# A change to a kernel

A Trainium2 kernel in Tile for eight cores. Each change is traced through the code before it is run; then its result is given, and at the end why.

## The inputs

From the reference program:

~~~python
kernel_name = 'mk_flamingo_gated_d1_seqx_r2_74310a'
~~~

The reference program's inputs, by name, type and shape, before any split over the cores:

~~~text
x: bfloat16 [16, 512, 512]
ctx_1024: bfloat16 [16, 512, 512]
g_xattn: bfloat16 [1]
g_ffn: bfloat16 [1]
L0_ffn_w1: bfloat16 [2048, 512]
L0_ffn_b1: bfloat16 [2048]
L0_ffn_w2: bfloat16 [512, 2048]
L0_ffn_b2: bfloat16 [512]
~~~

## The kernel

This version passes the check below.

~~~python
import concourse.bass as bass
import concourse.tile as tile
from concourse import mybir
from concourse.libnrt import PhysicalAddress, get_dma_mask_from_physical, logical_to_physical_core_id
from concourse.masks import make_identity
F32 = mybir.dt.float32
BF = mybir.dt.bfloat16
F16 = mybir.dt.float16
U16 = mybir.dt.uint16
ALU = mybir.AluOpType
ACTF = mybir.ActivationFunctionType
GROUP8 = [list(range(8))]
SC = 2.0**116
FLOOR = 2.0**-6
EDGE = 16.0 * 1.0325
NT = 8
L_LO, L_HI = 1e-20, 1e20
def input_shard_spec():
    ax = ("core_a", "core_b", "hbm")
    return {
        "L0_ffn_w1": (ax, None),
        "L0_ffn_w2": (None, ax),
    }
def kernel(tc: tile.TileContext, ins: dict, outs: list) -> None:
    nc = tc.nc
    x_d, c_d = ins["x"], ins["ctx_1024"]
    w1_d, b1_d, w2_d, b2_d = ins["L0_ffn_w1"], ins["L0_ffn_b1"], ins["L0_ffn_w2"], ins["L0_ffn_b2"]
    out_d = outs[0]
    from contextlib import ExitStack
    with ExitStack() as st:
        cp = st.enter_context(tc.sbuf_pool(name="const", bufs=1))
        wk = st.enter_context(tc.sbuf_pool(name="work", bufs=2))
        ps = st.enter_context(tc.psum_pool(name="ps", bufs=1))
        xb = cp.tile([128, NT, 512], BF, name="xb")
        cb = cp.tile([128, NT, 512], BF, name="cb")
        w1n = cp.tile([128, 2, 512], BF, name="w1n")
        w2n = cp.tile([128, 4, 256], BF, name="w2n")
        gn = cp.tile([128, 2], BF, name="gn")
        b1n = cp.tile([16, 128], BF, name="b1n")
        b2n = cp.tile([128, 512], BF, name="b2n")
        pida = nc.scalar.partition_id()
        xa = x_d[bass.ds(pida * 2, 1)].rearrange("b (i p) d -> p (b i) d", p=128)
        ca = c_d[bass.ds(pida * 2, 1)].rearrange("b (i p) d -> p (b i) d", p=128)
        nc.sync.dma_start(out=w1n[:], in_=w1_d.rearrange("(h p) d -> p h d", p=128))
        nc.scalar.dma_start(out=xb[:, 0:1], in_=xa[:, 0:1])
        nc.scalar.dma_start(out=cb[:, 0:2], in_=ca[:, 0:2])
        nc.scalar.dma_start(out=xb[:, 1:2], in_=xa[:, 1:2])
        pid = nc.sync.partition_id()
        xv = x_d[bass.ds(pid * 2, 2)].rearrange("b (i p) d -> p (b i) d", p=128)
        cv = c_d[bass.ds(pid * 2, 2)].rearrange("b (i p) d -> p (b i) d", p=128)
        nc.sync.dma_start(out=gn[:, 0:1], in_=ins["g_xattn"][:].partition_broadcast(128))
        nc.sync.dma_start(out=gn[:, 1:2], in_=ins["g_ffn"][:].partition_broadcast(128))
        nc.sync.dma_start(out=cb[:, 2:3], in_=cv[:, 2:3])
        nc.sync.dma_start(out=w2n[:], in_=w2_d.rearrange("(c p) h -> p c h", p=128))
        nc.sync.dma_start(out=xb[:, 2:4], in_=xv[:, 2:4])
        nc.sync.dma_start(out=b1n[:], in_=b1_d.rearrange("(c p) -> c p", p=128))
        nc.sync.dma_start(out=cb[:, 3:5], in_=cv[:, 3:5])
        nc.sync.dma_start(out=b2n[:], in_=b2_d[:].partition_broadcast(128))
        nc.sync.dma_start(out=xb[:, 4:8], in_=xv[:, 4:8])
        nc.sync.dma_start(out=cb[:, 5:8], in_=cv[:, 5:8])
        w2m = cp.tile([128, 2, 512], BF, name="w2m")
        nc.vector.memset(w2m[:, 0], 1.0)
        mhalf = cp.tile([128, 1], F32, name="mhalf")
        nc.gpsimd.memset(mhalf[:], -0.5)
        ident = cp.tile([128, 128], BF, name="ident")
        make_identity(nc, ident[:])
        tri = cp.tile([128, 4, 128], BF, name="tri")
        nc.vector.memset(tri[:], 1.0)
        nc.gpsimd.affine_select(out=tri[:], in_=tri[:], compare_op=ALU.is_ge, fill=0.0, base=0,
                                pattern=[[0, 4], [1, 128]], channel_multiplier=-1)
        tg = cp.tile([128, 2], F32, name="tg")
        warm = cp.tile([128, 1], F32, name="warm")
        nc.scalar.activation(warm[:], mhalf[:], ACTF.Tanh)
        bq = cp.tile([128, 512], F16, name="bq")
        vv = cp.tile([128, NT, 16, 33], BF, name="vv")
        nc.vector.memset(vv[:, :, :, 32:33], 1.0)
        w1m = cp.tile([128, 4, 256], BF, name="w1m")
        w1a = cp.tile([128, 8, 4, 256], BF, name="w1a")
        w2a = cp.tile([128, 8, 2, 512], BF, name="w2a")
        b1s = cp.tile([128, 16], F32, name="b1s")
        w2t = cp.tile([128, 2, 512], BF, name="w2t")
        w2s = cp.tile([128, 1024], BF, name="w2s")
        w2g = cp.tile([128, 1024], BF, name="w2g")
        qT = cp.tile([128, 4, NT * 128], BF, name="qT")
        kT = cp.tile([128, 4, NT * 128], BF, name="kT")
        rv = [cp.tile([128, 7, 514 if t == 6 else 512], BF, name=f"rv{t}") for t in range(NT)]
        nc.vector.memset(rv[6][:, :, 512:514], 1.0)
        ob6 = cp.tile([128, 514], BF, name="ob6")
        ov = out_d.rearrange("(r b) (i p) d -> b i p r d", b=2, p=128)
        scale = 1.0 / 32.0**0.5
        V, G, A, P = nc.vector, nc.gpsimd, nc.scalar, nc.tensor
        rcs = cp.tile([128, NT, 16], F32, name="rcs")
        def keys(t):
            lo, hi = (t // 4) * 4, (t // 4) * 4 + 3
            return [j for j in (t - 1, t, t + 1) if lo <= j <= hi]
        live, done = {}, set()
        def once(f):
            def g(*a):
                k = (f.__name__,) + tuple(v for v in a if isinstance(v, int) or v in ("q", "f"))
                if k not in done:
                    done.add(k)
                    f(*a)
            return g
        def tp(src, tag="tp", bufs=1):
            t = ps.tile([128, 4, 128], BF, name=tag, bufs=bufs)
            for k, s in enumerate(src):
                P.transpose(t[:, k], s, ident[:])
            return t
        def cols(a):
            return [a[:, k * 128:(k + 1) * 128] for k in range(4)]
        @once
        def ln_stats(tag, t, src):
            s6 = wk.tile([128, 6], F32, name="s6" + tag)
            mv = wk.tile([128, 2], F32, name="mv" + tag)
            V.bn_stats(s6[:], src)
            V.bn_aggr(mv[:], s6[:])
            live["mv" + tag, t] = mv
        @once
        def ln_rstd(tag, t):
            rs = wk.tile([128, 1], F32, name="rs" + tag)
            G.tensor_scalar(rs[:], live["mv" + tag, t][:, 1:2], 1e-5, None, op0=ALU.add)
            G.tensor_tensor(rs[:], rs[:], mhalf[:], op=ALU.pow)
            live["rs" + tag, t] = rs
        @once
        def ln_apply(tag, t, src, eng=V):
            xh = wk.tile([128, 512], BF, name="xh" + tag)
            mv, rs = live.pop(("mv" + tag, t)), live.pop(("rs" + tag, t))
            eng.tensor_scalar(xh[:], src, mv[:, 0:1], rs[:], op0=ALU.subtract, op1=ALU.mult)
            live["xh" + tag, t] = xh
        @once
        def S(t, kc):
            js = keys(t)
            n = len(js)
            s = ps.tile([128, 4, 512], F32, name="s", bufs=1)
            for jj, j in enumerate(js):
                for hh in range(4):
                    P.matmul(s[:, hh, jj * 128:(jj + 1) * 128],
                             lhsT=kT[32 * hh:32 * hh + 32, kc, j * 128:(j + 1) * 128],
                             rhs=qT[32 * hh:32 * hh + 32, kc, t * 128:(t + 1) * 128],
                             start=True, stop=True, tile_position=(32 * hh, 0))
            p = wk.tile([128, 4, 3, 128], BF, name="p", bufs=4)
            live["p", t, kc] = p[:]
            A.activation(p[:, :, 0:n], s[:].rearrange("p h (j q) -> p h j q", j=4)[:, :, 0:n], ACTF.Exp, scale=scale)
        def S2(t, kc):
            js = keys(t)
            s = ps.tile([128, 4, 512], F32, name="s", bufs=1)
            for u in range(2):
                for jj, j in enumerate(js):
                    for hh in range(4):
                        c0 = (2 * u + jj) * 128
                        P.matmul(s[:, hh, c0:c0 + 128],
                                 lhsT=kT[32 * hh:32 * hh + 32, kc + u, j * 128:(j + 1) * 128],
                                 rhs=qT[32 * hh:32 * hh + 32, kc + u, t * 128:(t + 1) * 128],
                                 start=True, stop=True, tile_position=(32 * hh, 0))
            p = wk.tile([128, 4, 4, 128], BF, name="pp", bufs=2)
            live["p", t, kc], live["p", t, kc + 1] = p[:, :, 0:2], p[:, :, 2:4]
            A.activation(p[:].rearrange("p h j q -> p h (j q)"), s[:], ACTF.Exp, scale=scale)
        @once
        def mask(t, kc, part=2):
            js = keys(t)
            n = len(js)
            p = live["p", t, kc]
            if js[0] < t and part != 1:
                G.affine_select(out=p[:, :, 0], in_=p[:, :, 0], compare_op=ALU.is_ge, fill=0.0, base=0,
                                pattern=[[0, 4], [-1, 128]], channel_multiplier=1)
            if js[-1] > t and part != 0:
                G.affine_select(out=p[:, :, n - 1], in_=p[:, :, n - 1], compare_op=ALU.is_ge, fill=0.0, base=0,
                                pattern=[[0, 4], [1, 128]], channel_multiplier=-1)
        @once
        def AV(t, kc, tag="tp", bufs=1):
            js = keys(t)
            n = len(js)
            p = live.pop(("p", t, kc))
            av = ps.tile([128, 4, 33], F32, name=tag, bufs=bufs)
            for hh in range(4):
                for jj, j in enumerate(js):
                    P.matmul(av[:, hh], lhsT=p[:, hh, jj], rhs=vv[:, j, kc * 4 + hh], start=jj == 0, stop=jj == n - 1)
            live["av", t, kc] = av
        @once
        def rcp(t, kc):
            V.reciprocal(rcs[:, t, kc * 4:kc * 4 + 4], live["av", t, kc][:, :, 32])
        @once
        def evac(t, kc):
            if kc == 0:
                live["at", t] = wk.tile([128, 512], F32, name="att")
            V.scalar_tensor_tensor(live["at", t][:, kc * 128:(kc + 1) * 128].rearrange("p (h e) -> p h e", h=4),
                                   live.pop(("av", t, kc))[:, :, 0:32], tg[:, 0:1],
                                   rcs[:, t, kc * 4:kc * 4 + 4].unsqueeze(2).broadcast_to([128, 4, 32]),
                                   op0=ALU.mult, op1=ALU.mult)
        @once
        def resA(t, eng=G):
            x1 = live["x1", t] = wk.tile([128, 512], F32, name="x1", bufs=4)
            eng.tensor_tensor(x1[:, 0:384], live["at", t][:, 0:384], xb[:, t, 0:384], op=ALU.add)
        @once
        def resB(t):
            V.tensor_tensor(live["x1", t][:, 384:512], live.pop(("at", t))[:, 384:512], xb[:, t, 384:512], op=ALU.add)
        @once
        def F1(t, pc):
            hb = wk.tile([128, 4, 128], BF, name="hb", bufs=3)
            f = ps.tile([128, 4, 128], F32, name="f1", bufs=2)
            xT = live["xT", t]
            for c in range(4):
                hc = pc * 4 + c
                for k in range(4):
                    P.matmul(f[:, c], lhsT=w1a[:, hc // 2, k, (hc % 2) * 128:(hc % 2) * 128 + 128], rhs=xT[:, k],
                             start=k == 0, stop=k == 3)
            for c in range(4):
                A.activation(hb[:, c], f[:, c], ACTF.Relu, bias=b1s[:, pc * 4 + c:pc * 4 + c + 1], scale=SC)
            live["hb", t, pc] = hb
        @once
        def Q(t, pc, n):
            if pc == 0 and n == 0:
                live["hq", t] = wk.tile([128, 16, 128], BF, name="hq")
            b = live["hb", t, pc][:].rearrange("p a b -> p (a b)")
            q = live["hq", t][:, pc * 4:pc * 4 + 4].rearrange("p a b -> p (a b)")
            if n == 0:
                live["hg", t, pc] = wk.tile([128, 512], BF, name="hg")
            g = live["hg", t, pc][:]
            if n == 0:
                V.tensor_scalar(g, b, SC * FLOOR, EDGE, op0=ALU.max, op1=ALU.mult)
            elif n == 1:
                V.tensor_scalar(g.bitcast(U16), g.bitcast(U16), 0x7F80, 0x0040, op0=ALU.bitwise_and, op1=ALU.bitwise_or)
            elif n == 2:
                V.tensor_tensor(q, b, g, op=ALU.add)
            else:
                V.tensor_tensor(q, q, g, op=ALU.subtract)
                del live["hb", t, pc], live["hg", t, pc]
        @once
        def F2(t, pc):
            if pc == 0:
                live["f2", t] = ps.tile([128, 512], F32, name="f2", bufs=1)
            for hc in range(pc * 4, pc * 4 + 4):
                P.matmul(live["f2", t][:], lhsT=live["hq", t][:, hc], rhs=w2a[:, hc // 2, hc % 2],
                         start=hc == 0, stop=hc == 15)
        @once
        def o16(t):
            o = wk.tile([128, 512], F16, name="o16")
            V.tensor_tensor(o[:], live.pop(("f2", t))[:], bq[:], op=ALU.add)
            live["o", t] = o
        @once
        def fin(t, eng):
            ob = ob6 if t == 6 else wk.tile([128, 512], BF, name="ob", bufs=4)
            eng.scalar_tensor_tensor(ob[:, 0:512], live.pop(("o", t))[:], tg[:, 1:2], live.pop(("x1", t))[:],
                                     op0=ALU.mult, op1=ALU.add)
            live["ob", t] = ob
        def send(cc, t):
            xfer(cc, t, live.pop(("ob", t))[:], rv[t][:], 2 + t, slice(0, 512))
        def xfer(cc, t, src, dst_all, n_sem, sl):
            sem = cc.sems[n_sem]
            for arm in tc.SwitchCoreId([mybir.EngineType.Pool], n=256):
                rank = arm.logical % 8
                base = arm.logical - rank
                phys = [logical_to_physical_core_id(base + r, arm.node_id_4) % 128 for r in range(8)]
                me = int(arm) % 128
                if rank:
                    dst = PhysicalAddress.from_phys(phys[0], node_id=arm.node_id_4)
                    cc.remote_dma(dst_all[:, rank - 1], src, remote_sem=sem, pid=dst.pnc,
                                  routing_id=dst.rid, dma_engine_mask=get_dma_mask_from_physical(me, phys[0]))
                else:
                    n = sum(bin(get_dma_mask_from_physical(p, me)).count("1") for p in phys[1:])
                    cc.wait_inc(sem, n, acquire=[dst_all])
            b, i = t // 4, t % 4
            nc.sync.dma_start(out=ov[b, i, :, 0, sl], in_=src[:, 0:sl.stop - sl.start])
            nc.sync.dma_start(out=ov[b, i, :, 1:8, sl], in_=dst_all[:, :, 0:sl.stop - sl.start], cond=pid < 1, cond_hint=False)
        w2f = w2t[:].rearrange("p a b -> p (a b)")
        w2q = [
            lambda: V.tensor_scalar(w2s[:], w2f, SC, None, op0=ALU.mult),
            lambda: V.tensor_scalar(w2g[:].bitcast(U16), w2f.bitcast(U16), 0x7FFF, None, op0=ALU.bitwise_and),
            lambda: V.tensor_scalar(w2g[:], w2g[:], FLOOR, SC * EDGE, op0=ALU.max, op1=ALU.mult),
            lambda: V.tensor_scalar(w2g[:].bitcast(U16), w2g[:].bitcast(U16), 0x7F80, 0x0040,
                                    op0=ALU.bitwise_and, op1=ALU.bitwise_or),
            lambda: V.tensor_tensor(w2s[:], w2s[:], w2g[:], op=ALU.add),
            lambda: V.tensor_tensor(w2s[:], w2s[:], w2g[:], op=ALU.subtract),
            lambda: V.tensor_scalar(w2m[:].rearrange("p a b -> p (a b)"), w2s[:], 1.0 / SC, 1.0 / SC,
                                    op0=ALU.mult, op1=ALU.mult),
        ]
        def kcopy(t, p, eng):
            if eng is A:
                A.activation(kT[:, :, t * 128:(t + 1) * 128], p[:], ACTF.Copy)
            else:
                V.tensor_copy(kT[:, :, t * 128:(t + 1) * 128], p[:])
        def busy(n, tag="f1", bufs=2):
            t = ps.tile([128, 512], F32, name=tag, bufs=bufs)
            for _ in range(n):
                P.matmul(t[:], lhsT=w2m[:, 0, 0:128], rhs=w2m[:, 0], start=True, stop=True)
        @once
        def ktp(t, tag="tp", bufs=1):
            live["ktp", t] = tp(cols(cb[:, t]), tag, bufs)
        @once
        def kcp(t, eng):
            kcopy(t, live.pop(("ktp", t)), eng)
        @once
        def qtp(t, tag="tp", bufs=1):
            live["qtp", t] = tp(cols(live.pop(("xhq", t))[:]), tag, bufs)
        @once
        def qcp(t):
            V.tensor_copy(qT[:, :, t * 128:(t + 1) * 128], live.pop(("qtp", t))[:])
        @once
        def xtp(t, tag="tp", bufs=1):
            live["xtp", t] = tp(cols(live.pop(("xhf", t))[:]), tag, bufs)
        @once
        def xcp(t):
            live["xT", t] = wk.tile([128, 4, 128], BF, name="xT")
            V.tensor_copy(live["xT", t][:], live.pop(("xtp", t))[:])
        @once
        def vcopy(t, eng=V):
            eng.tensor_copy(vv[:, t, :, 0:32], cb[:, t].rearrange("p (h e) -> p h e", h=16))
        ET = mybir.EngineType
        with tc.collective(replica_groups=GROUP8, shared_outs=[w1a[:], w2a[:]] + [r[:] for r in rv], sems=3 + NT) as cc, \
                tc.manual_schedule(engines={ET.PE, ET.Activation, ET.DVE, ET.Pool}):
            busy(4, "f2", 1)
            pw = [tp(cols(w1n[:, h]), "f1", 2) for h in range(2)]
            busy(2, "f2", 1)
            ln_stats("q", 0, xb[:, 0])
            ln_rstd("q", 0)
            V.tensor_copy(w1m[:, :, 0:128], pw[0][:])
            A.activation(w1m[:, :, 128:256], pw[1][:], ACTF.Copy)
            n1 = cc.remote_dma_broadcast_einops(w1a[:].rearrange("p r k f -> p r (k f)"),
                                                w1m[:].rearrange("p k f -> p (k f)"),
                                                remote_sem=cc.sems[0], repeat="R p f -> S p R f")
            ktp(0, "f2")
            ktp(1, "f1", 2)
            kcp(0, A)
            ln_apply("q", 0, xb[:, 0])
            kcp(1, V)
            A.activation(tg[:], gn[:], ACTF.Tanh)
            vcopy(0, G)
            vcopy(1, G)
            busy(1)
            qtp(0)
            qcp(0)
            S2(0, 0)
            ln_stats("q", 1, xb[:, 1])
            ln_rstd("q", 1)
            vcopy(2, G)
            pw = [tp([w2n[:, k, h * 128:(h + 1) * 128] for k in range(4)], "f1", 2) for h in range(2)]
            b1p = ps.tile([128, 16], BF, name="f1", bufs=2)
            P.transpose(b1p[:], b1n[:], ident[0:16, 0:16])
            for h in range(2):
                V.tensor_copy(w2t[:, h].rearrange("p (k c) -> p k c", k=4), pw[h][:])
            V.tensor_scalar(b1s[:], b1p[:], SC, None, op0=ALU.mult)
            ln_apply("q", 1, xb[:, 1])
            mask(0, 0)
            mask(0, 1)
            busy(4, "f2", 1)
            S2(0, 2)
            w2q[0]()
            w2q[1]()
            w2q[2]()
            qtp(1, "f2")
            qcp(1)
            ktp(2, "f1", 2)
            kcp(2, V)
            AV(0, 0)
            AV(0, 1, "f2")
            rcp(0, 0)
            rcp(0, 1)
            evac(0, 0)
            evac(0, 1)
            mask(0, 2)
            pl = live["p", 0, 3][:, :, 1]
            V.tensor_tensor(pl, pl, tri[:], op=ALU.mult)
            x10 = wk.tile([128, 512], F32, name="x1", bufs=4)
            s60 = wk.tile([128, 2, 6], F32, name="s60", bufs=1)
            live["x1", 0] = x10
            def res_half(h):
                sl = slice(h * 256, h * 256 + 256)
                V.tensor_tensor(x10[:, sl], live["at", 0][:, sl], xb[:, 0, sl], op=ALU.add)
                V.bn_stats(s60[:, h], x10[:, sl])
            res_half(0)
            busy(2)
            S(1, 0)
            AV(0, 2, "f1", 2)
            AV(0, 3, "f1", 2)
            mask(1, 0)
            rcp(0, 2)
            rcp(0, 3)
            evac(0, 2)
            evac(0, 3)
            res_half(1)
            mv = wk.tile([128, 2], F32, name="mvf")
            V.bn_aggr(mv[:], s60[:].rearrange("p a b -> p (a b)"))
            live["mvf", 0] = mv
            done.add(("ln_stats", "f", 0))
            ln_rstd("f", 0)
            busy(2, "f2", 1)
            S(1, 1)
            ktp(3, "f2")
            AV(1, 0)
            ln_stats("q", 2, xb[:, 2])
            w2q[3]()
            rcp(1, 0)
            evac(1, 0)
            S(1, 2)
            kcp(3, A)
            ln_apply("f", 0, live["x1", 0][:])
            mask(1, 1, 0)
            ln_rstd("q", 2)
            mask(1, 1, 1)
            w2q[4]()
            busy(4)
            xtp(0, "f1", 2)
            xcp(0)
            S(1, 3)
            mask(1, 2)
            ln_apply("q", 2, xb[:, 2])
            w2q[5]()
            cc.wait_inc(cc.sems[0], n1, acquire=[w1a[:]])
            F1(0, 0)
            qtp(2)
            w2q[6]()
            qcp(2)
            vcopy(3, G)
            n2 = cc.remote_dma_broadcast_einops(w2a[:].rearrange("p r k f -> p r (k f)"),
                                                w2m[:].rearrange("p k f -> p (k f)"),
                                                remote_sem=cc.sems[1], repeat="R p f -> S p R f")
            AV(1, 1, "f2")
            mask(1, 3)
            F1(0, 1)
            rcp(1, 1)
            evac(1, 1)
            S(2, 0)
            AV(1, 2)
            rcp(1, 2)
            evac(1, 2)
            AV(1, 3, "f2")
            resA(1)
            rcp(1, 3)
            evac(1, 3)
            mask(2, 0)
            F1(0, 2)
            S(2, 1)
            Q(0, 0, 0)
            resB(1)
            Q(0, 0, 1)
            ln_stats("f", 1, live["x1", 1][:])
            ln_rstd("f", 1)
            Q(0, 0, 2)
            Q(0, 0, 3)
            F1(0, 3)
            AV(2, 0)
            ln_stats("q", 3, xb[:, 3])
            mask(2, 1)
            ln_rstd("q", 3)
            ln_apply("f", 1, live["x1", 1][:])
            S(2, 2)
            xtp(1, "f2")
            rcp(2, 0)
            evac(2, 0)
            xcp(1)
            Q(0, 1, 0)
            Q(0, 1, 1)
            Q(0, 1, 2)
            Q(0, 1, 3)
            AV(2, 1)
            mask(2, 2)
            F1(1, 0)
            ln_apply("q", 3, xb[:, 3])
            S(2, 3)
            cc.wait_inc(cc.sems[1], n2, acquire=[w2a[:]])
            F2(0, 0)
            rcp(2, 1)
            evac(2, 1)
            Q(0, 2, 0)
            Q(0, 2, 1)
            qtp(3)
            qcp(3)
            Q(0, 2, 2)
            V.tensor_copy(bq[:], b2n[:])
            Q(0, 2, 3)
            vcopy(4, G)
            F2(0, 1)
            ktp(4)
            kcp(4, V)
            ln_stats("q", 4, xb[:, 4])
            ln_rstd("q", 4)
            for t in range(1, NT):
                a, c, d, e, p = t + 1, t + 2, t + 3, t + 4, t - 1
                def ok(u):
                    return 0 <= u < NT
                for pc in range(4):
                    F1(t, pc)
                    sq = (a, 3) if pc == 0 else (c, pc - 1)
                    if ok(sq[0]):
                        S(*sq)
                    pv = (a, pc + 1) if pc < 3 else (c, 0)
                    has = ("av",) + pv in live
                    if has:
                        rcp(*pv)
                    if pc == 0:
                        if has:
                            evac(*pv)
                        Q(p, 3, 0)
                        Q(p, 3, 1)
                        if ok(d):
                            ln_apply("q", d, xb[:, d])
                        Q(p, 3, 2)
                        Q(p, 3, 3)
                        if 1 < t < NT - 1:
                            fin(t - 2, V)
                    if pc == 1:
                        if has:
                            evac(*pv)
                            resA(a)
                        if ok(d):
                            qtp(d)
                        Q(t, 0, 0)
                        Q(t, 0, 1)
                        if ok(d):
                            qcp(d)
                        if t == NT - 1:
                            o16(p)
                        Q(t, 0, 2)
                        if t == NT - 1:
                            fin(p, V)
                            send(cc, p)
                        Q(t, 0, 3)
                    if pc == 2:
                        if has:
                            evac(*pv)
                            resB(a)
                        o16(p)
                        if ok(e):
                            ktp(e)
                        if ok(a):
                            ln_stats("f", a, live["x1", a][:])
                            ln_rstd("f", a)
                        if ok(e):
                            kcp(e, V)
                        Q(t, 1, 0)
                        Q(t, 1, 1)
                        Q(t, 1, 2)
                        Q(t, 1, 3)
                        if ok(a):
                            ln_apply("f", a, live["x1", a][:])
                    if pc == 3:
                        if has:
                            evac(*pv)
                        if ok(a):
                            xtp(a)
                        if t < NT - 1:
                            Q(t, 2, 0)
                            Q(t, 2, 1)
                        if ok(a):
                            xcp(a)
                        if t < NT - 1:
                            Q(t, 2, 2)
                            if t == NT - 2:
                                fin(p, V)
                                send(cc, p)
                            Q(t, 2, 3)
                        if ok(e):
                            ln_stats("q", e, xb[:, e])
                            ln_rstd("q", e)
                    if ok(sq[0]):
                        mask(*sq)
                    if pc == 2 and ok(e):
                        vcopy(e, G)
                    if t == NT - 1 and pc == 0:
                        F2(p, 2)
                        F2(p, 3)
                    if pc < 2:
                        F2(p, pc + 2)
                    elif t < NT - 1:
                        F2(t, pc - 2)
                    nx = (a, pc + 2) if pc < 2 else (c, pc - 2)
                    if ("p",) + nx in live:
                        AV(*nx)
                    if pc == 1 and 1 < t < NT - 1:
                        send(cc, t - 2)
                    if pc == 2 and t == 6:
                        rf = rcs[:].rearrange("p a b -> p (a b)")
                        ok1 = wk.tile([128, 128], BF, name="ok1", bufs=1)
                        ok2 = wk.tile([128, 128], BF, name="ok2", bufs=1)
                        G.tensor_scalar(ok1[:], rf, 1.0 / L_HI, None, op0=ALU.is_ge)
                        G.tensor_scalar(ok2[:], rf, 1.0 / L_LO, None, op0=ALU.is_le)
                        G.tensor_tensor(ok1[:], ok1[:], ok2[:], op=ALU.mult)
                    if pc == 3 and t == 6:
                        okm = wk.tile([128, 1], F32, name="okm", bufs=1)
                        V.tensor_reduce(okm[:], ok1[:], axis=mybir.AxisListType.X, op=ALU.min)
                        V.tensor_copy(ob6[:, 512:514], okm[:].broadcast_to([128, 2]))
            x1, hq = live.pop(("x1", 7)), live["hq", 7]
            acc = [ps.tile([128, 256], F32, name="f1", bufs=2) for _ in range(2)]
            ob = [wk.tile([128, 256], BF, name=f"obh{h}", bufs=1) for h in range(2)]
            def F2h(h, lo, hi):
                for hc in range(lo, hi):
                    P.matmul(acc[h][:], lhsT=hq[:, hc], rhs=w2a[:, hc // 2, hc % 2, h * 256:(h + 1) * 256],
                             start=hc == 0, stop=hc == 15)
            def out_half(h):
                o = wk.tile([128, 256], F16, name="oh", bufs=2)
                V.tensor_tensor(o[:], acc[h][:], bq[:, h * 256:(h + 1) * 256], op=ALU.add)
                V.scalar_tensor_tensor(ob[h][:], o[:], tg[:, 1:2], x1[:, h * 256:(h + 1) * 256], op0=ALU.mult, op1=ALU.add)
            F2h(0, 0, 8)
            F2h(1, 0, 8)
            for pc in (2, 3):
                for n in range(4):
                    Q(7, pc, n)
            F2h(0, 8, 12)
            F2h(1, 8, 12)
            F2h(0, 12, 16)
            out_half(0)
            F2h(1, 12, 16)
            xfer(cc, 7, ob[0][:], rv[7][:, :, 0:256], 2 + NT - 1, slice(0, 256))
            out_half(1)
            xfer(cc, 7, ob[1][:], rv[7][:, :, 256:512], 2 + NT, slice(256, 512))
            one = cp.tile([128, 1], BF, name="one")
            V.memset(one[:], 1.0)
            okp = ps.tile([1, 8], F32, name="tp", bufs=1)
            P.matmul(okp[:, 0:7], lhsT=one[:], rhs=rv[6][:, :, 512], start=True, stop=True)
            P.matmul(okp[:, 7:8], lhsT=one[:], rhs=ob6[:, 512:513], start=True, stop=True)
            oks = cp.tile([1, 1], F32, name="oks")
            bad = cp.tile([1, 1], mybir.dt.int32, name="bad")
            V.tensor_reduce(oks[:], okp[:], axis=mybir.AxisListType.X, op=ALU.add)
            V.tensor_scalar(bad[:], oks[:], 1023.5, None, op0=ALU.is_lt)
        redo = nc.values_load(bad[:, :], min_val=0, max_val=1)
        with tc.If(redo > 0):
            def area(t, dt):
                return rv[t][:].rearrange("p a b -> p (a b)")[:, 0:3072].bitcast(dt)
            neg = 1e9 * 32.0**0.5
            m01 = area(0, F32)[:, 0:384].rearrange("p (j k) -> p j k", j=3)
            mng = area(0, F32)[:, 384:768].rearrange("p (j k) -> p j k", j=3)
            sm = area(1, F32).rearrange("p (h k) -> p h k", h=4)
            pT = area(2, BF)[:, 0:1536].rearrange("p (h j q) -> p h j q", h=4, j=3)
            pq = area(3, BF)[:, 0:1536].rearrange("p (h k) -> p h k", h=4)
            G.memset(m01, 1.0)
            G.affine_select(out=m01[:, 0], in_=m01[:, 0], compare_op=ALU.is_ge, fill=0.0, base=0,
                            pattern=[[1, 128]], channel_multiplier=-1)
            G.affine_select(out=m01[:, 2], in_=m01[:, 2], compare_op=ALU.is_ge, fill=0.0, base=0,
                            pattern=[[-1, 128]], channel_multiplier=1)
            V.tensor_scalar(mng, m01, -1.0, neg, op0=ALU.add, op1=ALU.mult)
            def attend(t):
                js = keys(t)
                n = len(js)
                j0 = js[0] - t + 1
                for kc in range(4):
                    s = ps.tile([128, 4, 512], F32, name="s", bufs=1)
                    for hh in range(4):
                        P.matmul(s[:, hh, 0:n * 128], lhsT=qT[32 * hh:32 * hh + 32, kc, t * 128:(t + 1) * 128],
                                 rhs=kT[32 * hh:32 * hh + 32, kc, js[0] * 128:(js[-1] + 1) * 128],
                                 start=True, stop=True, tile_position=(32 * hh, 0))
                    mx = wk.tile([128, 4], F32, name="mx", bufs=1)
                    for hh in range(4):
                        w = sm[:, hh, 0:n * 128]
                        V.tensor_tensor(w.rearrange("p (j k) -> p j k", j=n),
                                        s[:, hh, 0:n * 128].rearrange("p (j k) -> p j k", j=n),
                                        m01[:, j0:j0 + n], op=ALU.mult)
                        V.tensor_tensor(w.rearrange("p (j k) -> p j k", j=n), w.rearrange("p (j k) -> p j k", j=n),
                                        mng[:, j0:j0 + n], op=ALU.add)
                    V.tensor_reduce(mx[:], sm[:, :, 0:n * 128], axis=mybir.AxisListType.X, op=ALU.max)
                    V.tensor_scalar(mx[:], mx[:], -scale, None, op0=ALU.mult)
                    for hh in range(4):
                        A.activation(pq[:, hh, 0:n * 128], sm[:, hh, 0:n * 128], ACTF.Exp, bias=mx[:, hh:hh + 1],
                                     scale=scale)
                    for hh in range(4):
                        x = tp([pq[:, hh, jj * 128:(jj + 1) * 128] for jj in range(n)])
                        V.tensor_copy(pT[:, hh, 0:n], x[:, 0:n])
                    av = ps.tile([128, 4, 33], F32, name="tp", bufs=1)
                    for hh in range(4):
                        for jj, j in enumerate(js):
                            P.matmul(av[:, hh], lhsT=pT[:, hh, jj], rhs=vv[:, j, kc * 4 + hh], start=jj == 0, stop=jj == n - 1)
                    live["av", t, kc] = av
                    rcp(t, kc)
                    evac(t, kc)
            with tc.For_i(0, 16) as b:
                done.clear()
                live.clear()
                nc.sync.dma_start(out=xb[:, 0:4], in_=x_d[bass.ds(b, 1)].rearrange("b (i p) d -> p (b i) d", p=128))
                nc.sync.dma_start(out=cb[:, 0:4], in_=c_d[bass.ds(b, 1)].rearrange("b (i p) d -> p (b i) d", p=128))
                for t in range(4):
                    ktp(t)
                    kcp(t, V)
                    vcopy(t)
                    ln_stats("q", t, xb[:, t])
                    ln_rstd("q", t)
                    ln_apply("q", t, xb[:, t])
                    qtp(t)
                    qcp(t)
                for t in range(4):
                    attend(t)
                    resA(t)
                    resB(t)
                    ln_stats("f", t, live["x1", t][:])
                    ln_rstd("f", t)
                    ln_apply("f", t, live["x1", t][:])
                    xtp(t)
                    xcp(t)
                    for pc in range(4):
                        F1(t, pc)
                        for n in range(4):
                            Q(t, pc, n)
                        F2(t, pc)
                    o16(t)
                    fin(t, V)
                    nc.sync.dma_start(out=out_d[bass.ds(b, 1), t * 128:(t + 1) * 128].rearrange("b p d -> p (b d)"),
                                      in_=live.pop(("ob", t))[:])
~~~

## The check

Each version is built for the chip and then run in the instruction-level simulator with its race detector on. The run must end, and the outputs must be finite and agree with the reference within bounds. A version can fail by a data race, a semaphore race, a deadlock, NaN or inf, wrong values, a read of memory that it has not written, or a refusal by the build. The simulator fills memory that was never written with NaN and refuses most reads of bytes that still belong to an earlier tile. Tile gives a tile its slot at its first write; tiles of one tag take their slots in the order in which the code first writes them, while other ready work may be reordered; a deadlock over slots is found when the kernel is built. The race detector takes semaphore waits and drains, with what follows from them, as order. Queue order serves between TensorE's matmuls and transposes, except in the row-tile case below; on another engine it does not order a compute instruction's write after an earlier compute instruction's read, whatever the distance. It also counts as data races, when nothing orders them, two engines on one PSUM bank and 32-partition quadrant, reads included; two matmuls from different row tiles of one tiling mode into one bank and quadrant; and two Pool instructions in which different Q7 cores both read or both write the same 16 partitions, the cores being counted from each operand's start partition. A wait on an engine's compute instruction covers its earlier compute instructions. Most reads of SBUF or PSUM bytes last written under another tensor's name are refused, padding included.

## Change 1, to the kernel above

~~~diff
--- before.py
+++ after.py
@@ -481,33 +481,45 @@
                 for pc in range(4):
                     F1(t, pc)
                     sq = (a, 3) if pc == 0 else (c, pc - 1)
+                    av = (a, pc + 2) if pc < 2 else (c, pc - 2)
+                    def second():
+                        if t == NT - 1 and pc == 0:
+                            F2(p, 2)
+                            F2(p, 3)
+                        if pc < 2:
+                            F2(p, pc + 2)
+                        elif t < NT - 1:
+                            F2(t, pc - 2)
+                        if ok(av[0]):
+                            AV(*av)
+                    def drain():
+                        if ok(av[0]):
+                            rcp(*av)
+                            evac(*av)
                     if ok(sq[0]):
                         S(*sq)
-                    pv = (a, pc + 1) if pc < 3 else (c, 0)
-                    has = ("av",) + pv in live
-                    if has:
-                        rcp(*pv)
+                        mask(*sq)
                     if pc == 0:
-                        if has:
-                            evac(*pv)
                         Q(p, 3, 0)
                         Q(p, 3, 1)
+                        second()
                         if ok(d):
                             ln_apply("q", d, xb[:, d])
                         Q(p, 3, 2)
                         Q(p, 3, 3)
+                        drain()
+                        if ok(a):
+                            resA(a)
                         if 1 < t < NT - 1:
                             fin(t - 2, V)
                     if pc == 1:
-                        if has:
-                            evac(*pv)
-                            resA(a)
                         if ok(d):
                             qtp(d)
+                        second()
                         Q(t, 0, 0)
-                        Q(t, 0, 1)
                         if ok(d):
                             qcp(d)
+                        Q(t, 0, 1)
                         if t == NT - 1:
                             o16(p)
                         Q(t, 0, 2)
@@ -515,57 +527,43 @@
                             fin(p, V)
                             send(cc, p)
                         Q(t, 0, 3)
+                        drain()
+                        if ok(a):
+                            resB(a)
                     if pc == 2:
-                        if has:
-                            evac(*pv)
-                            resB(a)
-                        o16(p)
                         if ok(e):
                             ktp(e)
+                        o16(p)
                         if ok(a):
                             ln_stats("f", a, live["x1", a][:])
                             ln_rstd("f", a)
                         if ok(e):
                             kcp(e, V)
+                            vcopy(e, G)
+                        second()
                         Q(t, 1, 0)
                         Q(t, 1, 1)
-                        Q(t, 1, 2)
-                        Q(t, 1, 3)
                         if ok(a):
                             ln_apply("f", a, live["x1", a][:])
+                        Q(t, 1, 2)
+                        drain()
+                        Q(t, 1, 3)
                     if pc == 3:
-                        if has:
-                            evac(*pv)
                         if ok(a):
                             xtp(a)
+                            xcp(a)
+                        second()
                         if t < NT - 1:
-                            Q(t, 2, 0)
-                            Q(t, 2, 1)
-                        if ok(a):
-                            xcp(a)
-                        if t < NT - 1:
-                            Q(t, 2, 2)
+                            for n in range(3):
+                                Q(t, 2, n)
                             if t == NT - 2:
                                 fin(p, V)
                                 send(cc, p)
                             Q(t, 2, 3)
+                        drain()
                         if ok(e):
                             ln_stats("q", e, xb[:, e])
                             ln_rstd("q", e)
-                    if ok(sq[0]):
-                        mask(*sq)
-                    if pc == 2 and ok(e):
-                        vcopy(e, G)
-                    if t == NT - 1 and pc == 0:
-                        F2(p, 2)
-                        F2(p, 3)
-                    if pc < 2:
-                        F2(p, pc + 2)
-                    elif t < NT - 1:
-                        F2(t, pc - 2)
-                    nx = (a, pc + 2) if pc < 2 else (c, pc - 2)
-                    if ("p",) + nx in live:
-                        AV(*nx)
                     if pc == 1 and 1 < t < NT - 1:
                         send(cc, t - 2)
                     if pc == 2 and t == 6:
~~~

### Trace

1. The diff, hunk by hunk, all inside `for t in range(1, NT)` / `for pc in range(4)`.
- Head: defines `av = (a, pc + 2) if pc < 2 else (c, pc - 2)`, a closure `second()` (F2 into tag `f2`, AV into PSUM tag `tp`) and a closure `drain()` (rcp into `rcs`, evac into `att`). `mask(*sq)` moves directly behind `S(*sq)` (tile `p`, Pool). The old `pv`/`has` handling goes.
- pc 0: `second()` goes between `Q(p, 3, 1)` and `Q(p, 3, 2)`; `drain()` and `resA(a)` come before `fin(t - 2, V)` (tag `x1`).
- pc 1: `second()` goes behind `qtp(d)`; `qcp(d)` moves ahead of `Q(t, 0, 1)`; `drain()` and `resB(a)` come last.
- pc 2: `ktp(e)` moves ahead of `o16(p)`, `vcopy(e, G)` moves behind `kcp`, `second()` goes before `Q(t, 1, 0)`, and `drain()` goes behind `Q(t, 1, 2)`.
- pc 3: `xcp(a)` follows `xtp(a)`, then `second()`, the three Q steps, and `drain()`.
- Tail: the old mask, vcopy, F2 and AV block is removed. Semaphores and shapes are untouched.

2. Do the indices of `av` always find a `p` tile, now that the guard is `ok(av[0])` instead of membership in `live`? At t=1 pc 0, av=(2,2), and `S(2, 2)` ran before the loop. At pc 1, av=(2,3), from `S(2, 3)` before the loop, masked by `mask(*sq)` at pc 0. At pc 2, av=(3,0), from S at pc 1. At pc 3, av=(3,1), from S at pc 2. At t=2 pc 0, av=(3,2), from S at t=1 pc 3. At t=6, a=7 gives (7,2) and (7,3), and c=8 fails `ok`. At t=7 nothing passes. Every AV finds its tile, and each mask is traced one pc before its AV, so this holds.

3. Does each evac have its tile, and does resA read complete columns? For a=2, kc 0 and 1 were evacuated before the loop by `evac(2, 0)` and `evac(2, 1)`, and kc 2 is evacuated by `drain()` at t=1 pc 0. For a=3, kc 0 comes at t=1 pc 2, kc 1 at pc 3, and kc 2 at t=2 pc 0. `resA` therefore reads columns 0:384 after all three, and `resB` follows `evac(a, 3)`. This agrees with `if kc == 0: live["at", t] = ...`.

4. Does the earlier `resA(a)` exceed four `x1` slots, since it now precedes `fin(t - 2)`? At t=2, x1 of 0, 1, 2 and 3 fill four slots. At t=3, x1 of 4 takes the slot of x1 0, whose last reader is `fin(0)` at t=2. At t=6, x1 of 7 follows x1 of 3, read by `fin(3)` at t=5. The slot is free in time in each case.

5. The single `tp` slot, a possible cycle. At pc 0, AV(a,2) is read by rcp and evac in the same pc. At pc 1, `qtp(d)` waits on that evac, AV(a,3) waits on `qcp(d)`, and `qcp` sits on VectorE behind `Q(t, 0, 0)`, which needs only the Relu of F1(t,0). At pc 2, `ktp(e)` waits on evac(a,3), and AV(c,0) waits on `kcp(e, V)`. At pc 3, `xtp(a)` waits on evac(c,0), and AV(c,1) waits on `xcp(a)`. In each pair the VectorE reader is traced ahead of the next TensorE writer and needs nothing later. No cycle forms.

6. The single `f2` slot. F2(t,0) at pc 2 needs `o16(p)`, which is traced in the same pc ahead of `second()`. F2(p,3), which o16 reads, is traced at pc 1. At t=7, o16(6) sits in pc 1 and its F2 calls are in pc 0. The slot order itself closes.

7. What does each F2 in `second()` read? `F2(p, 2)` at pc 0 reads `live["hq", p][:, 8:12]`, written by Q(p,2,2) and Q(p,2,3) at pc 3 of the trip before; for p=0 they were written before the loop. `F2(p, 3)` at pc 1 for t=1..6 reads columns 12:16, written by Q(p,3,2) and Q(p,3,3) at pc 0. Those trips are in order.

8. The last trip differs. At t=7, pc=0, p=6, `second()` enters `if t == NT - 1 and pc == 0:` and calls `F2(p, 2)` and then `F2(p, 3)`, which is F2(6,3). Is hq[6][:, 12:16] written by then? The Q calls traced so far in this pc are `Q(6, 3, 0)` and `Q(6, 3, 1)`. Step n=0 writes `g` from `b`, and n=1 rewrites `g` in place. The first write of `q` is n=2: `V.tensor_tensor(q, b, g, op=ALU.add)`. That call, `Q(p, 3, 2)`, stands after `second()`, with `Q(p, 3, 3)` behind it.

9. Could the `once` cache have run F2(6,3) or Q(6,3,2) earlier? At t=6 the F2 calls are F2(5,2), F2(5,3), F2(6,0) and F2(6,1). The Q calls at t=6 reach Q(6,0), Q(6,1) and Q(6,2) only. Neither key is in `done`, so both run for the first time at t=7 pc 0, the read first.

10. Could the machine still run the write first? Dependencies follow trace order, so the write in Q(6,3,2) is a write after that read and must wait for F2(6,3). TensorE is under manual schedule, so F2(6,3) stays where it is traced. The matmuls with hc = 12..15 therefore take as `lhsT` a region that tile hq[6] has not written on any schedule.

11. What lies in those bytes? `hq` lives in `wk` with bufs=2, so tile 6 has the slot of tile 4. Columns 12:16 there were last written under hq[4], by Q(4,3,3) at t=5. Columns 0:12 belong to hq[6], but 12:16 still belong to the earlier tile, and such a read is refused. The removed code put F2 behind all four Q calls of pc 0, so the order lost here is the move of `second()` itself.

12. Remaining places. `hb` has three slots: F1(t,2) reuses that of (p,3), released by Q(p,3,2) at pc 0. `p` has four, and at most a few are alive between S and AV. The flag reads at t=6 pc 2 take all of `rcs`, whose last write is rcp(7,3) at t=6 pc 1. `vcopy(e, G)` writes vv block e: at t=1 block 5, while AV(3,0) reads blocks 2 and 3; at t=2 AV(4,0) reads 4 and 5, both earlier. None of these adds a fault.

13. Weighing. Slots and indices close, and no build-time cycle over slots was found. One fault stands, certain on every schedule: F2(6,3) reads hq[6] columns 12:16 before Q(6,3,2) writes them, in bytes that still carry hq[4]. If stale values were let through, wrong rows for t=6 would follow, but the refused read is met first. The forecast is a read of another tile's data.

Verdict before the run: it reads memory that it has not written, or goes out of bounds (chance of passing: 3 in 100).

### Result

The version read memory that it had not written, or went out of bounds.

~~~text
concourse.bass_interp.WorkerFailure: Worker process crashed during simulation: 2 (exit code 1), 3 (exit code 1), 4 (exit code 1), 5 (exit code 1), 6 (exit code 1), 7 (exit code 1), 8 (exit code 1)
Worker 2 raised RuntimeError: Attempt to read data for sbuf tensor hq_3285 (id: 219) accessed memory that's potentially conflicting with
- hq_2263 (line 213, id: 176)
(The other workers' errors are in this exception's `raised`, and on stderr.)
~~~

## Trying a fix

Step 8 found this fault. On worker 2 the reading tensor is hq_3285 (id 219), likely tile 6 read by F2(6,3); hq_2263 (line 213, id 176) is likely tile 4 in step 11. The read has to follow Q(6,3,3), as pc 1's own F2 call does.

~~~diff
--- before.py
+++ after.py
@@ -484,7 +484,4 @@
                     av = (a, pc + 2) if pc < 2 else (c, pc - 2)
                     def second():
-                        if t == NT - 1 and pc == 0:
-                            F2(p, 2)
-                            F2(p, 3)
                         if pc < 2:
                             F2(p, pc + 2)
~~~

At t=7 the general line now runs F2(6,2) at pc 0 and F2(6,3) at pc 1, behind Q(6,3,2) and Q(6,3,3). All sixteen matmuls still precede o16(6), which pc 1 traces behind `second()`, so the `f2` tile is complete. F1(7,1) now goes ahead of F2(6,3), but its `f1` and `hb` slots are freed by earlier work. The remaining risk is a fault elsewhere in the reordered loop that the refused read hid. Chance of passing: 90 in 100.

The patched version passed the check.

The run confirms that F2(6,3), once behind Q(6,3,3), no longer reads another tile's bytes, and the check reports no second fault; it says nothing of a chip, since the patched version was not run on one. The patch cures the fault. It gives up issuing F2(6,3) at pc 0, ahead of F1(7,1). A call between `Q(p, 3, 3)` and `drain()` would keep that place.

## Why change 1 failed

The deciding rule is the check's refusal to read bytes that still belong to an earlier tile. Before the change, the special F2 block stood at the tail of pc 0, so both writes of `q` came first. A chip would be harmed too: the code orders the read before the write, so F2(6,3) would multiply stale values of another tile (not run).

The trace in hindsight. Steps 8 to 11 decided it, and they hold in what the fault needs.

Step 5 is false in "In each pair the VectorE reader is traced ahead of the next TensorE writer": at pc 1 `second()`, and with it AV(a,3), is traced before `qcp(d)`, which reads the `tp` tile that `qtp(d)` wrote. Its conclusion of no cycle stands, because `qcp(d)` comes on VectorE behind Q(t,0,0), which needs only F1(t,0), and that is traced ahead of AV(a,3). Step 9's list of the Q calls at t=6 leaves out Q(5,3,0) to Q(5,3,3) at pc 0; they do not write hq[6], so its conclusion stands as well.

The slot and index closures of steps 2 to 6 are consistent with the patched version passing.

To carry over. When a block of consumers moves ahead of part of a staged producer, run the last trip by hand, where a special branch such as `if t == NT - 1 and pc == 0:` may consume a piece that other trips only consume later.
